# A change to a kernel

A Trainium2 kernel in raw Bass. Each change is traced through the code before it is run; then its result is given, and at the end why.

## The inputs

From the reference program:

~~~python
kernel_name = 'mk_decoder_postln_d1_seqx_r8_56c187'
~~~

The reference program's inputs, by name, type and shape:

~~~text
x: float32 [16, 128, 128]
ctx_1024: float32 [16, 128, 128]
L0_attn_W_Q: float32 [16, 64, 128]
L0_attn_b_Q: float32 [16, 64]
L0_attn_W_K: float32 [16, 64, 128]
L0_attn_b_K: float32 [16, 64]
L0_attn_W_V: float32 [16, 64, 128]
L0_attn_b_V: float32 [16, 64]
L0_attn_W_O: float32 [16, 128, 64]
L0_attn_b_O: float32 [128]
L0_xattn_Wq: float32 [1024, 128]
L0_xattn_bq: float32 [1024]
L0_xattn_Wk: float32 [1024, 128]
L0_xattn_bk: float32 [1024]
L0_xattn_Wv: float32 [1024, 128]
L0_xattn_bv: float32 [1024]
L0_xattn_Wo: float32 [128, 1024]
L0_xattn_bo: float32 [128]
L0_ffn_routing_token: float32 [128]
L0_ffn_light_gamma: float32 [128]
L0_ffn_light_w1: float32 [128, 64]
L0_ffn_light_b1: float32 [64]
L0_ffn_light_w2: float32 [64, 128]
L0_ffn_light_b2: float32 [128]
L0_ffn_heavy_gamma: float32 [128]
L0_ffn_heavy_w1: float32 [128, 512]
L0_ffn_heavy_b1: float32 [512]
L0_ffn_heavy_w2: float32 [512, 128]
L0_ffn_heavy_b2: float32 [128]
~~~

## The kernel

This version passes the check below. Parts that the changes do not touch are left out, as marked.

~~~python
from contextlib import ExitStack
import concourse.bass as bass
from concourse import mybir
B, T, D = 16, 128, 128
H, DH = 16, 64
HD = H * DH
NC = HD // 128
HALF = T // 2
IH, J, K = 2, 4, 8
FH, FL = 512, 64
NF = FH // 128 + 1
GB = 4
BANK = 512
EPS = 1e-5
NG = B // GB
def build(nc, x_nat, x_t, ctx_t, w_qk, w_v, w_o, b_qk, b_v, b_o,
          w2_q, w2_k, w2_v, w2_o, b2_q, b2_k, b2_v, b2_o,
          w_up, g_light, g_heavy, w_down, w_down_light, b_up, bd_light, bd_heavy,
          ident_in, perm_in, mask_in, out):
    fp32 = mybir.dt.float32
    fp32r = mybir.dt.float32r
    ALU = mybir.AluOpType
    ACT = mybir.ActivationFunctionType
    AX = mybir.AxisListType
    ctx = ExitStack()
    with ctx:
        def sb(name, shape, dtype=fp32):
            return ctx.enter_context(nc.sbuf_tensor(name, shape, dtype))
        def sem(name):
            return ctx.enter_context(nc.semaphore(name))
# ... lines 31 to 64 left out
        row_sum = sb("row_sum", [T, H])
        row_inv = sb("row_inv", [T, H])
# ... lines 67 to 80 left out
        s2 = sb("s2", [128, IH * K * H])
# ... lines 82 to 84 left out
        pb = sb("pb", [128, IH * J * 2 * K * H])
        ot2 = sb("ot2", [128, K * H * 8])
        t2 = sb("t2", [T, D])
        st2 = sb("st2", [T, 6])
# ... lines 89 to 104 left out
        rs3 = sb("rs3", [T, GB])
        wqk, wv, wk2, wv2 = pb, pt, ot2, v2
        ps = ctx.enter_context(nc.psum_tensor("ps", [128, 8 * BANK], fp32))
        def bank(n, cols=BANK, banks=1):
            return ps[:, n * BANK:n * BANK + (banks - 1) * BANK + cols]
        T_BANK = [7, 0, 1, 6]
        V_BANK = [7, 0]
        PV_BANK = [1, 6]
        S_BANK = [7, 0, 1, 6]
        V2, O, PT2, X1T, PV2, Q2, O2, S2 = [2, 3], 4, 5, 2, [3, 4], [5, 2], 3, 4
        BLOCK_BANKS = {"A": [4, 5, 2, 3], "B": [2, 3, 4, 5], "C": [2, 3, 4, 5], "D": [2, 3, 4, 5],
                       "E": [2, 3, 4, 5], "F": [2, 3, 4, 5]}
        def dve_count(group, blk, r):
            return 8 * group + 2 * "ABCD".index(blk) + r + 1
        def k2_dve_count(group, blk, r):
            return 4 * group + 2 * "EF".index(blk) + r + 1
        def k2_act_count(group, blk, r):
            return 4 * group + 2 * "EF".index(blk) + r - 1
        def k2_half(c, h2, pp, kt2, src):
            return (kt2[64 * pp:64 * pp + 64, :].rearrange("p (b g t) -> p b g t", b=GB, g=H)[:, :, 2 * c + h2, :],
                    src.rearrange("p (b e t) -> p b e t", b=GB, e=2)[64 * h2:64 * h2 + 64, :, pp, :])
        def act_count(group, blk, r):
            return 8 * group + 2 * "ABCD".index(blk) + r - 1
        H_BANK, X2T_BANK, Y_BANK = [0, 1], 6, 7
        in_xres = [sem(f"in_xres{i}") for i in range(2)]
        in_xg, in_cg = sem("in_xg"), sem("in_cg")
        in_wqk = [sem(f"in_wqk{i}") for i in range(4)]
        in_bqk = sem("in_bqk")
        in_wv = sem("in_wv")
        in_ident = sem("in_ident")
        in_bv = sem("in_bv")
        in_wo = sem("in_wo")
        in_bo = sem("in_bo")
        in_perm = sem("in_perm")
# ... lines 139 to 150 left out
        mm_qk, mm_v, mm_s, mm_t, mm_pv, mm_o = (sem(n) for n in ("mm_qk", "mm_v", "mm_s", "mm_t", "mm_pv", "mm_o"))
        mm_x1t, mm_k2, mm_q2, mm_v2, mm_s2 = (sem(n) for n in ("mm_x1t", "mm_k2", "mm_q2", "mm_v2", "mm_s2"))
        mm_pt2, mm_pv2, mm_o2, mm_x2t = (sem(n) for n in ("mm_pt2", "mm_pv2", "mm_o2", "mm_x2t"))
        mm_h, mm_y = sem("mm_h"), sem("mm_y")
        qk_by_dve, qk_by_act = sem("qk_by_dve"), sem("qk_by_act")
        v_ready, max_ready, exp_ready = (sem(n) for n in ("v_ready", "max_ready", "exp_ready"))
        inv_ready, p_ready, pt_ready, ot_ready = (sem(n) for n in ("inv_ready", "p_ready", "pt_ready", "ot_ready"))
        xres_ready, sum1_ready, stats1_ready, mv1_ready = (sem(n) for n in ("xres_ready", "sum1_ready", "stats1_ready", "mv1_ready"))
        ve1_ready, rs1_ready, x1_ready, x1b_ready, x1t_ready = (sem(n) for n in ("ve1_ready", "rs1_ready", "x1_ready", "x1b_ready", "x1t_ready"))
        k2_by_dve, k2_by_act = sem("k2_by_dve"), sem("k2_by_act")
        q2_ready, v2s_ready, s2_ready = (sem(n) for n in ("q2_ready", "v2s_ready", "s2_ready"))
        mx2_ready, sub2_ready, exp2_ready, sum2_ready, inv2_ready, p2_ready = (
            sem(n) for n in ("mx2_ready", "sub2_ready", "exp2_ready", "sum2_ready", "inv2_ready", "p2_ready"))
        pb_ready, ot2_ready = sem("pb_ready"), sem("ot2_ready")
        sum2x_ready, stats2_ready, mv2_ready, ve2_ready, rs2_ready = (
            sem(n) for n in ("sum2x_ready", "stats2_ready", "mv2_ready", "ve2_ready", "rs2_ready"))
        x2_ready, ss_ready, ssm_ready, rn_ready, xn_ready, xnt_ready, x2b_ready = (
            sem(n) for n in ("x2_ready", "ss_ready", "ssm_ready", "rn_ready", "xn_ready", "xnt_ready", "x2b_ready"))
        zeroed, half_set, bq_scaled, wup_scaled, bd_summed = (sem(n) for n in ("zeroed", "half_set", "bq_scaled", "wup_scaled", "bd_summed"))
        ht_ready, y_read, stats3_ready, mv3_ready, ve3_ready, rs3_ready, out_ready = (
            sem(n) for n in ("ht_ready", "y_read", "stats3_ready", "mv3_ready", "ve3_ready", "rs3_ready", "out_ready"))
        block = ctx.enter_context(nc.Block())
        FIRST_LOOPED, LAST_LOOPED, LAST = 3, 14, B + 1
        def run_steps(eng, step):
            for s in range(FIRST_LOOPED):
                step(s, s // 2, s // GB, s % GB, s < B, 1 <= s <= B, s >= 2)
            with eng.Fori(0, (LAST_LOOPED + 1 - FIRST_LOOPED) // GB) as i:
                for n in range(FIRST_LOOPED, FIRST_LOOPED + GB):
                    step(GB * i + n, GB // 2 * i + n // 2, i + n // GB, n % GB, True, True, True)
            for s in range(LAST_LOOPED + 1, LAST):
                step(s, s // 2, s // GB, s % GB, s < B, 1 <= s <= B, s >= 2)
        SPLITS = ([(wqk, wqk_hi, wqk_lo, u, in_wqk[u]) for u in range(4)] + [(wv, wv_hi, wv_lo, u, in_wv) for u in range(2)] +
# ... lines 183 to 185 left out
        def _(sp):
            sp.dma_start(xg[:], x_t[0]).then_inc(in_xg, 16)
            for u in range(4):
                sp.dma_start(wqk[:, u * BANK:(u + 1) * BANK], w_qk[:, u * BANK:(u + 1) * BANK]).then_inc(in_wqk[u], 16)
            sp.dma_start(wv[:, 0:HD], w_v).then_inc(in_wv, 16)
            sp.dma_start(cg[:], ctx_t[0]).then_inc(in_cg, 16)
# ... lines 192 to 195 left out
            sp.dma_start(wo2[:], w2_o).then_inc(in_wo2, 16)
            def step(s, h, g, phase, a, bc, d):
                b_par = 1 - phase % 2
                if phase == 3 and not isinstance(s, int):
# ... lines 200 to 202 left out
                    sp.dma_start(cg[:], ctx_t[bass.ds(g + 1, 1)].rearrange("g p t -> p (g t)")).then_inc(in_cg, 16)
                if a and bc and not (isinstance(s, int) and s == B - 1):
                    sp.wait_ge(sum1_ready, s)
                    sp.dma_start(xres[b_par][:], x_nat[bass.ds(s + 1, 1)].rearrange("b p t -> p (b t)")).then_inc(in_xres[b_par], 16)
                if bc:
                    if d:
                        sp.wait_ge(mm_pv2, 2 * s - 2)
                    else:
                        sp.wait_ge(v2s_ready, 2 * s)
# ... lines 212 to 227 left out
        def _(pool):
# ... lines 229 to 234 left out
            for tile, src in ((bdl_row[:], bd_light.partition_broadcast(128)), (bdh_row[:], bd_heavy.partition_broadcast(128)),
                              (gam[:, 0:1], g_light), (gam[:, 1:2], g_heavy), (wup[:], w_up),
                              (wdn[:], w_down), (wdl[:], w_down_light), (bup[:], b_up)):
                pool.dma_start(tile, src).then_inc(in_ffn, 16)
            pool.wait_ge(in_bo, 16)
            pool.wait_ge(in_ffn, 8 * 16)
# ... lines 241 to 243 left out
            pool.wait_ge(in_bo2, 16)
            s2v = s2[:].rearrange("p (i g) -> p i g", g=H)
            def softmax2(s):
                pool.wait_ge(mx2_ready, s - 1)
                nc.gpsimd.tensor_tensor(s2v, s2v, mx2[:].unsqueeze(2).to_broadcast([128, IH * K, H]),
                                        ALU.subtract).then_inc(sub2_ready, 1)
                pool.wait_ge(inv2_ready, s - 1)
                nc.gpsimd.tensor_tensor(s2v, s2v, inv2[:].unsqueeze(2).to_broadcast([128, IH * K, H]),
                                        ALU.mult).then_inc(p2_ready, 1)
            def rstd2(s):
                pool.wait_ge(mv2_ready, s - 1)
                nc.gpsimd.tensor_tensor(ve2[:], mv2[:, 1:2], eps[:, 0:1], ALU.add).then_inc(ve2_ready, 1)
                pool.wait_ge(ve2_ready, s - 1)
                nc.gpsimd.tensor_tensor(rs2[:], ve2[:], minus_half[:, 0:1], ALU.pow).then_inc(rs2_ready, 1)
            def rms2(s):
                pool.wait_ge(ssm_ready, s - 1)
                nc.gpsimd.tensor_tensor(rn[:], ssm[:], minus_half[:, 0:1], ALU.pow).then_inc(rn_ready, 1)
                nc.gpsimd.tensor_tensor(x2b[:, bass.ds((s - 2) * D, D)], x2[:], bdl_row[:], ALU.add).then_inc(x2b_ready, 1)
            def step(s, h, g, phase, a, bc, d):
# ... lines 263 to 266 left out
                if d:
                    softmax2(s)
                if bc:
                    pool.wait_ge(mv1_ready, s)
                    nc.gpsimd.tensor_tensor(ve1[:], mv1[:, 1:2], eps[:, 0:1], ALU.add).then_inc(ve1_ready, 1)
                    pool.wait_ge(ve1_ready, s)
                    nc.gpsimd.tensor_tensor(rs1[:], ve1[:], minus_half[:, 0:1], ALU.pow).then_inc(rs1_ready, 1)
                    pool.wait_ge(x1_ready, s)
                    nc.gpsimd.tensor_tensor(x1b[b_par][:], x1[:], bo2_row[:], ALU.add).then_inc(x1b_ready, 1)
                for half in range(2):
                    if a:
                        pool.wait_ge(inv_ready, 2 * s + half + 1)
                        ph = p[:, half * 8 * T:(half + 1) * 8 * T].rearrange("q (h k) -> q h k", h=8)
                        nc.gpsimd.tensor_tensor(ph, ph, row_inv[:, 8 * half:8 * half + 8].unsqueeze(2).to_broadcast([T, 8, T]),
                                                ALU.mult).then_inc(p_ready, 1)
                    if d and half == 0:
                        rstd2(s)
                if d:
                    rms2(s)
            run_steps(pool, step)
            for g in range(B // GB):
                if g == 0:
                    softmax2(LAST)
                if g == 2:
                    rstd2(LAST)
                    rms2(LAST)
                pool.wait_ge(mv3_ready, g + 1)
                nc.gpsimd.tensor_tensor(ve3[:], mv3[:].rearrange("p (b m) -> p b m", m=2)[:, :, 1], eps[:], ALU.add).then_inc(ve3_ready, 1)
                pool.wait_ge(ve3_ready, g + 1)
                nc.gpsimd.tensor_tensor(rs3[:], ve3[:], minus_half[:], ALU.pow).then_inc(rs3_ready, 1)
        @block.scalar
        def _(act):
            for tile, src, s_in in ((bqk[:], b_qk, in_bqk), (xres[0][:], x_nat[0], in_xres[0]), (ident[:], ident_in, in_ident),
                                    (bv[:], b_v, in_bv), (perm[:], perm_in, in_perm), (bk2[:], b2_k, in_bqk2),
                                    (bq2[:], b2_q, in_bqk2), (mask[:], mask_in, in_mask), (xres[1][:], x_nat[1], in_xres[1])):
                act.dma_start(tile, src).then_inc(s_in, 16)
            def split_hi(n):
                tile, hi, _, u, loaded = SPLITS[n]
                act.wait_ge(loaded, 16)
                nc.scalar.activation(hi[:, u * BANK:(u + 1) * BANK], tile[:, u * BANK:(u + 1) * BANK], ACT.Copy).then_inc(w_hi, 1)
            def x_high(group):
                act.wait_ge(in_xg, 16 * group + 16)
                nc.scalar.activation(xg_hi[:], xg[:], ACT.Copy).then_inc(x_hi, 1)
            def c_high(group):
                act.wait_ge(in_cg, 16 * group + 16)
                nc.scalar.activation(cg_hi[:], cg[:], ACT.Copy).then_inc(c_hi, 1)
            def qk_out(group, blk):
                for r in (2, 3):
                    u = 4 * "ABCD".index(blk) + r
                    dst = (qt if u < NC else kt)[:, (u % NC) * GB * T:(u % NC + 1) * GB * T]
                    act.wait_ge(mm_qk, 16 * group + u + 1)
                    nc.scalar.activation(dst, bank(BLOCK_BANKS[blk][r]), ACT.Identity, bias=bqk[:, u:u + 1],
                                         scale=DH ** -0.5 if u < NC else 1.0).then_inc(qk_by_act, 1)
            def k2_out(group, blk):
                for r in (2, 3):
                    c = 4 * "EF".index(blk) + r
                    act.wait_ge(mm_k2, 8 * group + c + 1)
                    for h2 in range(2):
                        for pp in range(2):
                            dst, src = k2_half(c, h2, pp, kt2, bank(BLOCK_BANKS[blk][r]))
                            last = nc.scalar.activation(dst, src, ACT.Identity, bias=bk2[64 * h2:64 * h2 + 64, c:c + 1])
                    last.then_inc(k2_by_act, 1)
            def exp2(s):
                act.wait_ge(sub2_ready, s - 1)
                nc.scalar.activation(s2[:], s2[:], ACT.Exp, scale=DH ** -0.5).then_inc(exp2_ready, 1)
            def regrouped(s, ih):
                act.wait_ge(mm_pv2, 2 * (s - 2) + ih + 1)
                nc.scalar.activation(
                    ot2[:].rearrange("p (k h e) -> p k h e", k=K, h=H)[:, :, :, ih * J:(ih + 1) * J].rearrange("p k h j -> p j k h"),
                    bank(PV2[ih]).rearrange("p (j k h) -> p j k h", j=J, k=K), ACT.Copy).then_inc(ot2_ready, 1)
            def normed_x2(s):
                act.wait_ge(rn_ready, s - 1)
                nc.scalar.activation(xn[:], x2[:], ACT.Copy, scale=rn[:, 0:1]).then_inc(xn_ready, 1)
            def x2_transposed(s, where):
                act.wait_ge(mm_x2t, s - 1)
                nc.scalar.activation(xnt[:, bass.ds((s - 2) * T, T)], bank(where, T), ACT.Copy).then_inc(xnt_ready, 1)
            def step(s, h, g, phase, a, bc, d):
                par, b_par = phase % 2, 1 - phase % 2
                def transposed(u):
                    act.wait_ge(mm_t, 4 * s - 4 + u + 1)
                    nc.scalar.activation(pt[:, u * BANK:(u + 1) * BANK], bank(T_BANK[u]), ACT.Copy).then_inc(pt_ready, 1)
                def exponentials(q):
                    act.wait_ge(max_ready, 4 * s + q + 1)
                    for pos in range(4):
                        hd = 8 * (q // 2) + 2 * pos + q % 2
                        last = nc.scalar.activation(p[:, hd * T:(hd + 1) * T], bank(S_BANK[q])[:, pos * T:(pos + 1) * T], ACT.Exp,
                                                    bias=neg_max[:, hd:hd + 1], accum_out=row_sum[:, hd:hd + 1])
                    last.then_inc(exp_ready, 1)
                static = isinstance(s, int)
                if static and s == 0:
                    x_high(0)
                    split_hi(0)
                    split_hi(1)
                    act.wait_ge(bq_scaled, 1)
                    qk_out(0, "A")
                    split_hi(2)
                    qk_out(0, "B")
                    split_hi(3)
                if bc:
                    transposed(0)
                    transposed(1)
                if phase == 0 and a:
                    qk_out(g, "C")
                if static and s == 0:
                    split_hi(4)
                    split_hi(5)
                if bc:
                    transposed(2)
                    transposed(3)
# ... lines 376 to 378 left out
                    qk_out(g, "D")
                if phase == 1 and a:
                    k2_out(g, "F")
                if static and s == 0:
                    c_high(0)
                    split_hi(6)
                    split_hi(7)
                if a:
                    for u in range(2):
                        act.wait_ge(mm_v, 2 * s + u + 1)
                        nc.scalar.activation(v[par][:, u * BANK:(u + 1) * BANK], bank(V_BANK[u]), ACT.Copy).then_inc(v_ready, 1)
                if not static or s > 2:
                    x2_transposed(s - 1, V_BANK[0])
                if a:
                    exponentials(0)
                if phase == 0 and bc and a:
                    act.wait_ge(mm_v2, 2 * s)
                    c_high(g)
                if bc:
                    act.wait_ge(mm_x1t, s)
                    nc.scalar.activation(x1t[:], bank(X1T, T), ACT.Copy).then_inc(x1t_ready, 1)
                if a:
                    exponentials(1)
                if phase == 3 and not static:
                    act.wait_ge(mm_v, 2 * s + 2)
                    x_high(g + 1)
                if a:
                    exponentials(2)
                if d:
                    regrouped(s, 0)
                if a:
                    exponentials(3)
                if d:
                    regrouped(s, 1)
                if phase == 3 and not static:
                    qk_out(g + 1, "A")
                if static and s == 0:
                    split_hi(8)
                    split_hi(9)
                if bc:
                    act.wait_ge(mm_s2, s)
                    sp2 = bank(S2, BANK, 2).rearrange("p (i g j) -> p i g j", g=H, j=J)
                    for j in range(J):
                        last = nc.scalar.activation(s2[32 * j:32 * j + 32, :].rearrange("p (i g) -> p i g", g=H),
                                                    sp2[32 * j:32 * j + 32, :, :, j], ACT.Copy)
                    last.then_inc(s2_ready, 1)
                if d:
                    normed_x2(s)
                if phase == 3 and not static:
                    qk_out(g + 1, "B")
                if phase == 0 and a:
                    if static and s == 0:
                        act.wait_ge(in_bqk2, 32)
                    k2_out(g, "E")
            run_steps(act, step)
            act.wait_ge(in_ffn, 8 * 16)
            for g in range(B // GB):
                if g == 0:
                    exp2(LAST)
                    x2_transposed(LAST - 1, X2T_BANK)
                if g == 1:
                    regrouped(LAST, 0)
                    regrouped(LAST, 1)
                if g == 3:
                    normed_x2(LAST)
                    x2_transposed(LAST, X2T_BANK)
                for c in range(NF):
                    m = 128 if c < NF - 1 else FL
                    act.wait_ge(mm_h, NF * g + c + 1)
                    nc.scalar.activation(ht[c][0:m, :], bank(H_BANK[(NF * g + c) % 2])[0:m, :], ACT.Gelu,
                                         bias=bup[0:m, c:c + 1]).then_inc(ht_ready, 1)
        @block.vector
        def _(dve):
            dve.wait_ge(in_bqk, 16)
            nc.vector.tensor_scalar(bqk[:, 0:NC], bqk[:, 0:NC], DH ** -0.5, None, ALU.mult).then_inc(bq_scaled, 1)
            dve.wait_ge(bq_scaled, 1)
            s2v = s2[:].rearrange("p (i g) -> p i g", g=H)
            def split_lo(n):
                tile, hi, lo, u, _ = SPLITS[n]
                cols = slice(u * BANK, (u + 1) * BANK)
                dve.wait_ge(w_hi, n + 1)
                nc.vector.tensor_tensor(lo[:, cols], tile[:, cols], hi[:, cols].bitcast(fp32), ALU.subtract).then_inc(w_lo, 1)
            def x_low(group):
                dve.wait_ge(x_hi, group + 1)
                nc.vector.tensor_tensor(xg_lo[:], xg[:], xg_hi[:].bitcast(fp32), ALU.subtract).then_inc(x_lo, 1)
            def c_low(group):
                dve.wait_ge(c_hi, group + 1)
                nc.vector.tensor_tensor(cg_lo[:], cg[:], cg_hi[:].bitcast(fp32), ALU.subtract).then_inc(c_lo, 1)
            def qk_out(group, blk):
                for r in (0, 1):
                    u = 4 * "ABCD".index(blk) + r
                    dst = (qt if u < NC else kt)[:, (u % NC) * GB * T:(u % NC + 1) * GB * T]
                    dve.wait_ge(mm_qk, 16 * group + u + 1)
                    nc.vector.tensor_scalar(dst, bank(BLOCK_BANKS[blk][r]), DH ** -0.5 if u < NC else 1.0, bqk[:, u:u + 1],
                                            ALU.mult, ALU.add).then_inc(qk_by_dve, 1)
            def k2_out(group, blk):
                for r in (0, 1):
                    c = 4 * "EF".index(blk) + r
                    dve.wait_ge(mm_k2, 8 * group + c + 1)
                    for h2 in range(2):
                        for pp in range(2):
                            dst, src = k2_half(c, h2, pp, kt2, bank(BLOCK_BANKS[blk][r]))
                            last = nc.vector.tensor_scalar(dst, src, bk2[64 * h2:64 * h2 + 64, c:c + 1], None, ALU.add)
                    last.then_inc(k2_by_dve, 1)
            def max2(s):
                dve.wait_ge(s2_ready, s - 1)
                nc.vector.reduce_max(mx2[:], s2v, AX.X).then_inc(mx2_ready, 1)
            def sums2(s):
                dve.wait_ge(exp2_ready, s - 1)
                nc.vector.reduce_sum(sum2[:], s2v, AX.X).then_inc(sum2_ready, 1)
                dve.wait_ge(sum2_ready, s - 1)
                nc.vector.reciprocal(inv2[:], sum2[:]).then_inc(inv2_ready, 1)
            def block_diagonal(s, ih):
                dve.wait_ge(mm_pt2, s - 1)
                o = pb[:, ih * 1024:(ih + 1) * 1024].rearrange("p (q k h) -> p q k h", q=2 * J, k=K)
                i = bank(PT2)[:, ih * 128:(ih + 1) * 128].rearrange("p (q h) -> p q h", h=H)
                nc.vector.tensor_tensor(o, i.unsqueeze(2).to_broadcast([128, 2 * J, K, H]),
                                        mask[:].unsqueeze(1).unsqueeze(3).to_broadcast([128, 2 * J, K, H]),
                                        ALU.mult).then_inc(pb_ready, 1)
            def stats2(s, par):
                dve.wait_ge(mm_o2, s - 1)
                dve.wait_ge(x1b_ready, s - 1)
                nc.vector.tensor_tensor(t2[:], bank(O2, D), x1b[par][:], ALU.add).then_inc(sum2x_ready, 1)
                dve.wait_ge(sum2x_ready, s - 1)
                nc.vector.bn_stats(st2[:], t2[:]).then_inc(stats2_ready, 1)
                dve.wait_ge(bq_scaled, 1)
                dve.wait_ge(stats2_ready, s - 1)
                nc.vector.bn_aggr(mv2[:], st2[:]).then_inc(mv2_ready, 1)
            def x2_out(s):
                dve.wait_ge(rs2_ready, s - 1)
                nc.vector.tensor_scalar(x2[:], t2[:], mv2[:, 0:1], rs2[:, 0:1], ALU.subtract, ALU.mult).then_inc(x2_ready, 1)
                dve.wait_ge(x2_ready, s - 1)
                nc.vector.tensor_tensor_reduce(out=sq[:], in0=x2[:], in1=x2[:], scale=1.0, scalar=0.0,
                                               op0=ALU.mult, op1=ALU.add, accum_out=ss[:, 0:1]).then_inc(ss_ready, 1)
                dve.wait_ge(ss_ready, s - 1)
                nc.vector.tensor_scalar(ssm[:], ss[:], 1e-24, None, ALU.max).then_inc(ssm_ready, 1)
            def step(s, h, g, phase, a, bc, d):
                par, b_par = phase % 2, 1 - phase % 2
                static = isinstance(s, int)
                def q2_out(u):
                    dve.wait_ge(mm_q2, 2 * s - 2 + u + 1)
                    src = bank(Q2[u]).rearrange("p (c e t) -> p c e t", c=4, e=2)
                    for h2 in range(2):
                        rows = slice(64 * h2, 64 * h2 + 64)
                        for pp in range(2):
                            o = qb[64 * pp:64 * pp + 64, :].rearrange("p (t e h) -> p t e h", e=2, h=H)[:, :, pp, 8 * u + h2:8 * u + 8:2]
                            last = nc.vector.tensor_tensor(o, src[rows, :, pp, :].rearrange("p c t -> p t c"),
                                                           bq2[rows, 4 * u:4 * u + 4].unsqueeze(1).to_broadcast([64, HALF, 4]), ALU.add)
                    last.then_inc(q2_ready, 1)
                def score_max(q):
                    first = 8 * (q // 2) + q % 2
                    dve.wait_ge(mm_s, 4 * s + q + 1)
                    nc.vector.reduce_max(neg_max[:, first:first + 7:2], bank(S_BANK[q]).rearrange("p (h k) -> p h k", h=4),
                                         AX.X, negate=True).then_inc(max_ready, 1)
# ... lines 533 to 553 left out
                if static and s == 0:
                    c_low(0)
                    split_lo(6)
                    split_lo(7)
                if bc:
                    if static and s == 1:
                        dve.wait_ge(in_bv, 16)
                    for u in range(2):
                        dve.wait_ge(mm_pv, 2 * s - 2 + u + 1)
                        nc.vector.tensor_tensor(ot[:, u * BANK:(u + 1) * BANK].rearrange("p (c t) -> p c t", c=4),
                                                bank(PV_BANK[u]).rearrange("p (c t) -> p c t", c=4),
                                                bv[:, 4 * u:4 * u + 4].unsqueeze(2).to_broadcast([128, 4, T]),
# ... lines 566 to 570 left out
                    for u in range(2):
                        dve.wait_ge(mm_v2, 2 * s - 2 + u + 1)
                        nc.vector.tensor_tensor(v2s[:, u * BANK:(u + 1) * BANK], bank(V2[u]),
                                                bv2_row[:, u * BANK:(u + 1) * BANK], ALU.add).then_inc(v2s_ready, 1)
                    dve.wait_ge(mm_o, s)
                    dve.wait_ge(xres_ready, s)
                    nc.vector.tensor_tensor(t1[:], bank(O, D), xres[b_par][:], ALU.add).then_inc(sum1_ready, 1)
                    dve.wait_ge(sum1_ready, s)
                    nc.vector.bn_stats(st1[:], t1[:]).then_inc(stats1_ready, 1)
                    dve.wait_ge(bq_scaled, 1)
                    dve.wait_ge(stats1_ready, s)
                    nc.vector.bn_aggr(mv1[:], st1[:]).then_inc(mv1_ready, 1)
                if d:
                    dve.wait_ge(in_mask, 16)
                    block_diagonal(s, 0)
                if bc:
                    dve.wait_ge(rs1_ready, s)
                    nc.vector.tensor_scalar(x1[:], t1[:], mv1[:, 0:1], rs1[:, 0:1], ALU.subtract, ALU.mult).then_inc(x1_ready, 1)
                if a:
                    score_max(0)
                    score_max(1)
                if d:
                    block_diagonal(s, 1)
                if a:
                    score_max(2)
                    score_max(3)
                if phase == 3 and not static:
                    x_low(g + 1)
                if phase == 0 and a and bc:
                    c_low(g)
                if bc:
                    if static and s == 1:
                        dve.wait_ge(zeroed, 1)
                        dve.wait_ge(in_bqk2, 32)
                    q2_out(0)
                if a:
                    dve.wait_ge(exp_ready, 4 * s + 2)
                    nc.vector.reciprocal(row_inv[:, 0:8], row_sum[:, 0:8]).then_inc(inv_ready, 1)
                if bc:
                    q2_out(1)
                if d:
                    stats2(s, par)
                if phase == 3 and not static:
                    qk_out(g + 1, "A")
                if d:
                    x2_out(s)
                if a:
                    dve.wait_ge(exp_ready, 4 * s + 4)
                    nc.vector.reciprocal(row_inv[:, 8:16], row_sum[:, 8:16]).then_inc(inv_ready, 1)
                if static and s == 0:
                    split_lo(8)
                    split_lo(9)
                    dve.wait_ge(in_bqk2, 32)
                if phase == 0 and a:
                    k2_out(g, "E")
                if phase == 3 and not static:
                    qk_out(g + 1, "B")
                if static and s == 1:
                    dve.wait_ge(in_ffn, 8 * 16)
                    nc.vector.tensor_scalar(wup[:, 0:FH], wup[:, 0:FH], gam[:, 1:2], D ** 0.5, ALU.mult, ALU.mult).then_inc(wup_scaled, 1)
                    nc.vector.tensor_scalar(wup[:, FH:FH + FL], wup[:, FH:FH + FL], gam[:, 0:1], D ** 0.5, ALU.mult, ALU.mult).then_inc(wup_scaled, 1)
            run_steps(dve, step)
            def norm3(g):
                t3v = t3[:].rearrange("p (b d) -> p b d", b=GB)
                dve.wait_ge(x2b_ready, GB * (g + 1))
                dve.wait_ge(mm_y, g + 1)
                if g:
                    dve.wait_ge(out_ready, g)
                nc.vector.tensor_tensor(t3[:], bank(Y_BANK), x2b[:, g * (GB * D):(g + 1) * (GB * D)], ALU.add).then_inc(y_read, 1)
                dve.wait_ge(y_read, g + 1)
                for bb in range(GB):
                    last = nc.vector.bn_stats(st3[:, 6 * bb:6 * bb + 6], t3v[:, bb, :])
                last.then_inc(stats3_ready, 1)
                dve.wait_ge(stats3_ready, g + 1)
                for bb in range(GB):
                    last = nc.vector.bn_aggr(mv3[:, 2 * bb:2 * bb + 2], st3[:, 6 * bb:6 * bb + 6])
                last.then_inc(mv3_ready, 1)
                dve.wait_ge(rs3_ready, g + 1)
                for bb in range(GB):
                    col = (g * GB + bb) * D
                    last = nc.vector.tensor_scalar(x2b[:, col:col + D], t3v[:, bb, :], mv3[:, 2 * bb:2 * bb + 1],
                                                   rs3[:, bb:bb + 1], ALU.subtract, ALU.mult)
                last.then_inc(out_ready, 1)
            max2(LAST)
            sums2(LAST)
            block_diagonal(LAST, 0)
            block_diagonal(LAST, 1)
            norm3(0)
            norm3(1)
            stats2(LAST, LAST % 2)
            x2_out(LAST)
            norm3(2)
            norm3(3)
        @block.tensor
        def _(pe):
            def product3(out_cols, w_hi_cols, w_lo_cols, m_hi, m_lo):
                nc.tensor.matmul(out_cols, w_hi_cols, m_hi, start=True, stop=False)
                nc.tensor.matmul(out_cols, w_hi_cols, m_lo, start=False, stop=False)
                return nc.tensor.matmul(out_cols, w_lo_cols, m_hi, start=False, stop=True)
            def project_qk(group, blk, before):
                for r in range(4):
                    u = 4 * "ABCD".index(blk) + r
                    before(r)
                    cols = slice(u * 128, (u + 1) * 128)
                    product3(bank(BLOCK_BANKS[blk][r]), wqk_hi[:, cols], wqk_lo[:, cols], xg_hi[:], xg_lo[:]).then_inc(mm_qk, 1)
            def project_k2(group, blk, before):
                for r in range(4):
                    c = 4 * "EF".index(blk) + r
                    before(r)
                    cols = slice(c * 128, (c + 1) * 128)
                    product3(bank(BLOCK_BANKS[blk][r]), wk2_hi[:, cols], wk2_lo[:, cols], cg_hi[:], cg_lo[:]).then_inc(mm_k2, 1)
            def transpose_p2(s):
                pe.wait_ge(p2_ready, s - 1)
                for ih in range(IH):
                    last = nc.tensor.transpose(bank(PT2)[:, ih * 128:(ih + 1) * 128], s2[:, ih * 128:(ih + 1) * 128], ident[:])
                last.then_inc(mm_pt2, 1)
            def weighted_v2(s, ih):
                pe.wait_ge(pb_ready, 2 * (s - 2) + ih + 1)
                for q in range(2 * J):
                    pp = q % 2
                    last = nc.tensor.matmul(bank(PV2[ih])[64 * pp:64 * pp + 64, (q // 2) * 128:(q // 2 + 1) * 128],
                                            v2[:, (q * IH + ih) * DH:(q * IH + ih + 1) * DH],
                                            pb[:, (ih * 2 * J + q) * 128:(ih * 2 * J + q + 1) * 128], start=True, stop=True)
                last.then_inc(mm_pv2, 1)
            def project_o2(s):
                pe.wait_ge(ot2_ready, 2 * (s - 2) + 2)
                for k in range(K):
                    last = nc.tensor.matmul(bank(O2, D), ot2[:, k * 128:(k + 1) * 128], wo2[:, k * D:(k + 1) * D],
                                            start=k == 0, stop=k == K - 1)
                last.then_inc(mm_o2, 1)
            def transpose_x2(s, where):
                pe.wait_ge(xn_ready, s - 1)
                nc.tensor.transpose(bank(where, T), xn[:], ident[:]).then_inc(mm_x2t, 1)
            def step(s, h, g, phase, a, bc, d):
                par, b_par = phase % 2, 1 - phase % 2
                static = isinstance(s, int)
                late = not static or s > 2
                def read(r, before):
                    group, blk = before
                    if r < 2:
                        pe.wait_ge(qk_by_dve, dve_count(group, blk, r))
                    else:
                        pe.wait_ge(qk_by_act, act_count(group, blk, r))
                def read_k2(r, blk):
                    if r < 2:
                        pe.wait_ge(k2_by_dve, k2_dve_count(g, blk, r))
                    else:
                        pe.wait_ge(k2_by_act, k2_act_count(g, blk, r))
                def ring_wait(r):
                    if phase == 0 and a:
                        read(r, (g, "D"))
                    elif phase == 1 and a:
                        read_k2(r, "F")
                    elif r == 2:
                        pe.wait_ge(s2_ready, s - 1)
                def transpose_p(u):
                    if u % 2 == 0:
                        pe.wait_ge(p_ready, 2 * s - 2 + u // 2 + 1)
                    for i in range(4):
                        hd = 4 * u + i
                        last = nc.tensor.transpose(bank(T_BANK[u])[:, i * T:(i + 1) * T], p[:, hd * T:(hd + 1) * T], ident[:])
                    last.then_inc(mm_t, 1)
                if static and s == 0:
                    pe.wait_ge(x_lo, 1)
                    pe.wait_ge(w_lo, WQK_SPLIT[0])
                    project_qk(0, "A", lambda r: None)
# ... lines 737 to 739 left out
                if static and s == 1:
                    pe.wait_ge(in_ident, 16)
                if bc:
                    transpose_p(0)
                    transpose_p(1)
                if phase == 0 and a:
                    project_qk(g, "C", lambda r: read(r, (g, "B")))
                    if static and s == 0:
                        pe.wait_ge(w_lo, WQK_SPLIT[3])
                if bc:
                    transpose_p(2)
                    transpose_p(3)
# ... lines 752 to 755 left out
                if a:
                    if static and s == 0:
                        pe.wait_ge(w_lo, WV_SPLIT)
                    if bc:
                        pe.wait_ge(pt_ready, 4 * s - 4 + 2)
                    own = slice(phase * T, (phase + 1) * T)
                    for u in range(2):
                        cols = slice(u * BANK, (u + 1) * BANK)
                        nc.tensor.matmul(bank(V_BANK[u]), xg_lo[:, own], wv_hi[:, cols], start=True, stop=False)
                        nc.tensor.matmul(bank(V_BANK[u]), xg_hi[:, own], wv_hi[:, cols], start=False, stop=False)
# ... lines 766 to 823 left out
                def project_q2(u):
                    for c in range(4):
                        last = nc.tensor.matmul(bank(Q2[u])[:, c * T:(c + 1) * T],
                                                wq2[:, (4 * u + c) * 128:(4 * u + c + 1) * 128], x1t[:], start=True, stop=True)
                    last.then_inc(mm_q2, 1)
# ... lines 829 to 832 left out
                if bc:
                    if static and s == 1:
                        pe.wait_ge(in_wq2, 16)
                    if d:
                        pe.wait_ge(pb_ready, 2 * (s - 2) + 2)
                    pe.wait_ge(x1t_ready, s)
                    project_q2(0)
# ... lines 840 to 847 left out
                if phase == 3 and not static:
                    pe.wait_ge(x_lo, g + 2)
                    after = [lambda: None, lambda: pe.wait_ge(q2_ready, 2 * s - 1), lambda: pe.wait_ge(q2_ready, 2 * s),
                             lambda: pe.wait_ge(sum2x_ready, s - 1)]
                    project_qk(g + 1, "A", lambda r: after[r]())
                    read(0, (g + 1, "A"))
                    read(1, (g + 1, "A"))
                if bc:
# ... lines 856 to 860 left out
                    for i in range(IH * K):
                        last = nc.tensor.matmul(bank(S2, BANK, 2)[:, i * H * J:(i + 1) * H * J],
                                                qb[:, i * 128:(i + 1) * 128],
                                                kt2[:].rearrange("p (b g t) -> p b g t", b=GB, g=H)[:, (phase - 1) % GB, :, J * i:J * i + J], start=True, stop=True)
                    last.then_inc(mm_s2, 1)
                if phase == 3 and not static:
                    project_qk(g + 1, "B", lambda r: read(r + 2, (g + 1, "A")) if r < 2 else pe.wait_ge(s2_ready, s))
                if phase == 0 and a:
                    if static and s == 0:
                        pe.wait_ge(w_lo, WK2_SPLIT)
                    pe.wait_ge(c_lo, g + 1)
                    def before_e(r):
                        if static and s == 0:
                            read(r, (0, "D"))
                        elif r == 1:
                            pe.wait_ge(sum2x_ready, s - 1)
                        elif r >= 2:
                            pe.wait_ge(s2_ready, s)
                    project_k2(g, "E", before_e)
            run_steps(pe, step)
            def up(g, c):
                m = 128 if c < NF - 1 else FL
                nc.tensor.matmul(bank(H_BANK[(NF * g + c) % 2])[0:m, :], wup[:, c * 128:c * 128 + m],
                                 xnt[:, g * (GB * T):(g + 1) * (GB * T)], start=True, stop=True).then_inc(mm_h, 1)
            def down(g, c):
                m = 128 if c < NF - 1 else FL
                pe.wait_ge(ht_ready, NF * g + c + 1)
                if c == 0 and g:
                    pe.wait_ge(y_read, g)
                for bb in range(GB):
                    w = wdn[:, c * D:(c + 1) * D] if c < NF - 1 else wdl[:]
                    last = nc.tensor.matmul(bank(Y_BANK)[:, bb * D:(bb + 1) * D], ht[c][0:m, bb * T:(bb + 1) * T], w,
                                            start=c == 0 and bb == 0, stop=c == NF - 1, skip_group_check=True)
                return last
# ... lines 895 to 915 left out
def kernel(x, ctx_1024, L0_attn_W_Q, L0_attn_b_Q, L0_attn_W_K, L0_attn_b_K, L0_attn_W_V, L0_attn_b_V, L0_attn_W_O,
# ... lines 917 to 922 left out
    def a(z):
        return np.ascontiguousarray(np.asarray(z))
    def chunks(z):
        return a(np.asarray(z).reshape(-1, 128).T)
# ... lines 927 to 967 left out
    args = {n: nc.dram_tensor(n, z.shape, mybir.dt.from_np(z.dtype), kind="ExternalInput").ap() for n, z in arrays.items()}
    out = nc.dram_tensor("out", (B, T, D), mybir.dt.float32, kind="ExternalOutput").ap()
# ... lines 970 to 973 left out
~~~

## The check

Each version is built for the chip and then run in the instruction-level simulator with its race detector on. The run must end, and the outputs must be finite and agree with the reference within bounds. A version can fail by a data race, a semaphore race, a deadlock, NaN or inf, wrong values, a read of memory that it has not written, or a refusal by the build. The simulator fills memory that was never written with NaN and refuses most reads of bytes that still belong to an earlier tile. The race detector takes semaphore waits and drains, with what follows from them, as order. Queue order serves between TensorE's matmuls and transposes, except in the row-tile case below; on another engine it does not order a compute instruction's write after an earlier compute instruction's read, whatever the distance. It also counts as data races, when nothing orders them, two engines on one PSUM bank and 32-partition quadrant, reads included; two matmuls from different row tiles of one tiling mode into one bank and quadrant; and two Pool instructions in which different Q7 cores both read or both write the same 16 partitions, the cores being counted from each operand's start partition. A wait on an engine's compute instruction covers its earlier compute instructions. Most reads of SBUF or PSUM bytes last written under another tensor's name are refused, padding included.

## Change 1, to the kernel above

~~~diff
--- before.py
+++ after.py
@@ -123,6 +123,9 @@
         def k2_half(c, h2, pp, kt2, src):
             return (kt2[64 * pp:64 * pp + 64, :].rearrange("p (b g t) -> p b g t", b=GB, g=H)[:, :, 2 * c + h2, :],
                     src.rearrange("p (b e t) -> p b e t", b=GB, e=2)[64 * h2:64 * h2 + 64, :, pp, :])
+        def ot2_half(ih):
+            return (ot2[:].rearrange("p (k h e) -> p k h e", k=K, h=H)[:, :, :, ih * J:(ih + 1) * J].rearrange("p k h j -> p j k h"),
+                    bank(PV2[ih]).rearrange("p (j k h) -> p j k h", j=J, k=K))
         def act_count(group, blk, r):
             return 8 * group + 2 * "ABCD".index(blk) + r - 1
         H_BANK, X2T_BANK, Y_BANK = [0, 1], 6, 7
@@ -161,7 +164,7 @@
         q2_ready, v2s_ready, s2_ready = (sem(n) for n in ("q2_ready", "v2s_ready", "s2_ready"))
         mx2_ready, sub2_ready, exp2_ready, sum2_ready, inv2_ready, p2_ready = (
             sem(n) for n in ("mx2_ready", "sub2_ready", "exp2_ready", "sum2_ready", "inv2_ready", "p2_ready"))
-        pb_ready, ot2_ready = sem("pb_ready"), sem("ot2_ready")
+        pb_ready, ot2_by_act, ot2_by_dve = sem("pb_ready"), sem("ot2_by_act"), sem("ot2_by_dve")
         sum2x_ready, stats2_ready, mv2_ready, ve2_ready, rs2_ready = (
             sem(n) for n in ("sum2x_ready", "stats2_ready", "mv2_ready", "ve2_ready", "rs2_ready"))
         x2_ready, ss_ready, ssm_ready, rn_ready, xn_ready, xnt_ready, x2b_ready = (
@@ -279,9 +282,8 @@
                         ph = p[:, half * 8 * T:(half + 1) * 8 * T].rearrange("q (h k) -> q h k", h=8)
                         nc.gpsimd.tensor_tensor(ph, ph, row_inv[:, 8 * half:8 * half + 8].unsqueeze(2).to_broadcast([T, 8, T]),
                                                 ALU.mult).then_inc(p_ready, 1)
-                    if d and half == 0:
-                        rstd2(s)
-                if d:
+                if d:
+                    rstd2(s)
                     rms2(s)
             run_steps(pool, step)
             for g in range(B // GB):
@@ -329,11 +331,10 @@
             def exp2(s):
                 act.wait_ge(sub2_ready, s - 1)
                 nc.scalar.activation(s2[:], s2[:], ACT.Exp, scale=DH ** -0.5).then_inc(exp2_ready, 1)
-            def regrouped(s, ih):
-                act.wait_ge(mm_pv2, 2 * (s - 2) + ih + 1)
-                nc.scalar.activation(
-                    ot2[:].rearrange("p (k h e) -> p k h e", k=K, h=H)[:, :, :, ih * J:(ih + 1) * J].rearrange("p k h j -> p j k h"),
-                    bank(PV2[ih]).rearrange("p (j k h) -> p j k h", j=J, k=K), ACT.Copy).then_inc(ot2_ready, 1)
+            def regrouped(s):
+                act.wait_ge(mm_pv2, 2 * (s - 2) + 1)
+                dst, src = ot2_half(0)
+                nc.scalar.activation(dst, src, ACT.Copy).then_inc(ot2_by_act, 1)
             def normed_x2(s):
                 act.wait_ge(rn_ready, s - 1)
                 nc.scalar.activation(xn[:], x2[:], ACT.Copy, scale=rn[:, 0:1]).then_inc(xn_ready, 1)
@@ -388,6 +389,7 @@
                         act.wait_ge(mm_v, 2 * s + u + 1)
                         nc.scalar.activation(v[par][:, u * BANK:(u + 1) * BANK], bank(V_BANK[u]), ACT.Copy).then_inc(v_ready, 1)
                 if not static or s > 2:
+                    normed_x2(s - 1)
                     x2_transposed(s - 1, V_BANK[0])
                 if a:
                     exponentials(0)
@@ -402,28 +404,16 @@
                 if phase == 3 and not static:
                     act.wait_ge(mm_v, 2 * s + 2)
                     x_high(g + 1)
+                if d:
+                    regrouped(s)
                 if a:
                     exponentials(2)
-                if d:
-                    regrouped(s, 0)
-                if a:
                     exponentials(3)
-                if d:
-                    regrouped(s, 1)
                 if phase == 3 and not static:
                     qk_out(g + 1, "A")
                 if static and s == 0:
                     split_hi(8)
                     split_hi(9)
-                if bc:
-                    act.wait_ge(mm_s2, s)
-                    sp2 = bank(S2, BANK, 2).rearrange("p (i g j) -> p i g j", g=H, j=J)
-                    for j in range(J):
-                        last = nc.scalar.activation(s2[32 * j:32 * j + 32, :].rearrange("p (i g) -> p i g", g=H),
-                                                    sp2[32 * j:32 * j + 32, :, :, j], ACT.Copy)
-                    last.then_inc(s2_ready, 1)
-                if d:
-                    normed_x2(s)
                 if phase == 3 and not static:
                     qk_out(g + 1, "B")
                 if phase == 0 and a:
@@ -435,10 +425,10 @@
             for g in range(B // GB):
                 if g == 0:
                     exp2(LAST)
+                    normed_x2(LAST - 1)
                     x2_transposed(LAST - 1, X2T_BANK)
                 if g == 1:
-                    regrouped(LAST, 0)
-                    regrouped(LAST, 1)
+                    regrouped(LAST)
                 if g == 3:
                     normed_x2(LAST)
                     x2_transposed(LAST, X2T_BANK)
@@ -480,6 +470,10 @@
                             dst, src = k2_half(c, h2, pp, kt2, bank(BLOCK_BANKS[blk][r]))
                             last = nc.vector.tensor_scalar(dst, src, bk2[64 * h2:64 * h2 + 64, c:c + 1], None, ALU.add)
                     last.then_inc(k2_by_dve, 1)
+            def regrouped(s):
+                dve.wait_ge(mm_pv2, 2 * (s - 2) + 2)
+                dst, src = ot2_half(1)
+                nc.vector.tensor_copy(dst, src).then_inc(ot2_by_dve, 1)
             def max2(s):
                 dve.wait_ge(s2_ready, s - 1)
                 nc.vector.reduce_max(mx2[:], s2v, AX.X).then_inc(mx2_ready, 1)
@@ -583,11 +577,12 @@
                 if d:
                     dve.wait_ge(in_mask, 16)
                     block_diagonal(s, 0)
+                if a:
+                    score_max(0)
                 if bc:
                     dve.wait_ge(rs1_ready, s)
                     nc.vector.tensor_scalar(x1[:], t1[:], mv1[:, 0:1], rs1[:, 0:1], ALU.subtract, ALU.mult).then_inc(x1_ready, 1)
                 if a:
-                    score_max(0)
                     score_max(1)
                 if d:
                     block_diagonal(s, 1)
@@ -606,17 +601,26 @@
                 if a:
                     dve.wait_ge(exp_ready, 4 * s + 2)
                     nc.vector.reciprocal(row_inv[:, 0:8], row_sum[:, 0:8]).then_inc(inv_ready, 1)
+                if d:
+                    regrouped(s)
                 if bc:
                     q2_out(1)
+                if a:
+                    dve.wait_ge(exp_ready, 4 * s + 4)
+                    nc.vector.reciprocal(row_inv[:, 8:16], row_sum[:, 8:16]).then_inc(inv_ready, 1)
                 if d:
                     stats2(s, par)
                 if phase == 3 and not static:
                     qk_out(g + 1, "A")
                 if d:
                     x2_out(s)
-                if a:
-                    dve.wait_ge(exp_ready, 4 * s + 4)
-                    nc.vector.reciprocal(row_inv[:, 8:16], row_sum[:, 8:16]).then_inc(inv_ready, 1)
+                if bc:
+                    dve.wait_ge(mm_s2, s)
+                    sp2 = bank(S2, BANK, 2).rearrange("p (i g j) -> p i g j", g=H, j=J)
+                    for j in range(J):
+                        last = nc.vector.tensor_copy(s2[32 * j:32 * j + 32, :].rearrange("p (i g) -> p i g", g=H),
+                                                    sp2[32 * j:32 * j + 32, :, :, j])
+                    last.then_inc(s2_ready, 1)
                 if static and s == 0:
                     split_lo(8)
                     split_lo(9)
@@ -656,6 +660,7 @@
             block_diagonal(LAST, 0)
             block_diagonal(LAST, 1)
             norm3(0)
+            regrouped(LAST)
             norm3(1)
             stats2(LAST, LAST % 2)
             x2_out(LAST)
@@ -693,7 +698,8 @@
                                             pb[:, (ih * 2 * J + q) * 128:(ih * 2 * J + q + 1) * 128], start=True, stop=True)
                 last.then_inc(mm_pv2, 1)
             def project_o2(s):
-                pe.wait_ge(ot2_ready, 2 * (s - 2) + 2)
+                pe.wait_ge(ot2_by_act, s - 1)
+                pe.wait_ge(ot2_by_dve, s - 1)
                 for k in range(K):
                     last = nc.tensor.matmul(bank(O2, D), ot2[:, k * 128:(k + 1) * 128], wo2[:, k * D:(k + 1) * D],
                                             start=k == 0, stop=k == K - 1)
~~~

### Trace

1. Hunks in order.
- `ot2_half(ih)`: names the regroup views of `ot2` and bank `PV2[ih]` (3, 4).
- `ot2_ready` is split into `ot2_by_act` and `ot2_by_dve`.
- Pool: `rstd2(s)` moves from between the two `p` halves to after both.
- ACT: `regrouped(s)` does half 0 only and runs before `exponentials(2)`. The copy of S2 (banks 4, 5) into `s2` leaves. `normed_x2(s-1)` moves to the next step, before `x2_transposed(s - 1, ...)`; the tail changes likewise.
- DVE: new `regrouped` (half 1). `score_max(0)` goes before x1. The second `row_inv` reciprocal goes before `stats2`. The S2 copy comes after `x2_out`. Tail: `regrouped(LAST)` after `norm3(0)`.
- PE: `project_o2` waits for both semaphores at `s - 1`.

2. Counts. At s=2, ACT waits `mm_pv2` 1, DVE waits 2, and PE needs 1 and 1. At s=10: 17, 18, and 9 and 9. At LAST=17: 31, 32, and 16 and 16. Each engine increments once for every s from 2 to 17, so the counts agree. `xn_ready`: steps 3 to 16 run `normed_x2` for 2 to 15, and the tail runs 16 and 17, sixteen in all. `s2_ready` still gets one increment per s from 1 to 16.

3. Operand legality. `nc.vector.tensor_copy(dst, src)` has one PSUM input and an fp32 SBUF output, three free dims [4, 8, 16]. The S2 copy reads 32-partition rows starting at 32j on both sides; 1024 columns as (16, 16, 4) fit `s2` of 256 columns. All are legal for VectorE.

4. Can the two regroup writers collide in `ot2`? ACT writes e 0..3 and DVE e 4..7 of each group of eight, so the bytes are disjoint. The earlier reader is `project_o2(s-1)`, earlier on PE than the matmul that raises `mm_pv2`; both writers wait on that. The `wk2` alias of `ot2` was read by the splits before `w_lo` let PE start K2, so those reads are behind the same chain.

5. PSUM at the regroup. Bank 3 is read by ACT while bank 4 is written by PE or read by DVE: separate banks. `project_o2` writes bank 3 after both waits, and the S2 matmuls write bank 4 later on PE. Phase 3 "A" r=0 writes bank 4 with no wait of its own; its safety needs `project_o2` to precede it, and lines 840 to 847 are left out.

6. `s2` overwritten by DVE. Former readers are DVE `max2` and `sums2`, ACT exp, Pool subtract and multiply, and PE `transpose_p2`. DVE's `block_diagonal` waits `mm_pt2` s-1 earlier in the step, which is behind all of them. The next reader, `max2(s+1)`, waits `s2_ready` s. At s=1 there is no earlier user of the softmax. PE reuse of banks 4, 5 waits `s2_ready` in "B" r≥2, "E" r≥2 and `ring_wait(2)`.

7. `x2` and `rn` now have a late reader, `normed_x2(s-1)` in ACT step s. Does `x2_out(s)` overwrite `x2` under it? For s ≤ 15 DVE first waits `exp_ready` 4s+4, after the ACT read. At s=16, `a` is false, but `q2_out` waits `mm_q2`, PE waits `x1t_ready` 16, and ACT issues that copy after `normed_x2(15)`. In the tail `norm3(0)` waits `mm_y` 1, behind the Gelu, behind `normed_x2(16)`. `rn` is rewritten only after `x2_out`. `xn` is rewritten after the `mm_x2t` wait of the previous `x2_transposed`.

8. Deadlock, phase 3. DVE: `exp_ready` 4s+2, `regrouped`, `q2_out(1)`, `exp_ready` 4s+4, `stats2`, "A", `x2_out`, S2 copy, "B". ACT: exponentials 0, 1, `x_high`, `regrouped`, exponentials 2, 3, "A", "B". ACT's regroup needs PV2, which needs `pb_ready`, raised earlier. PE "A" r=3 needs `sum2x_ready`, for which DVE needs exponentials 3, before ACT's "A". Pool's `rstd2` now follows half 1, whose `inv_ready` 2s+2 DVE raises before `stats2`; without that move `x2_out` would have hung. PE "B" r≥2 needs `s2_ready` s, raised before DVE waits for "B". No cycle.

9. Phase 0: DVE copies S2 before `k2_out(g,"E")`; PE "E" r=1 needs `sum2x_ready` and r≥2 `s2_ready`, all earlier on DVE. No cycle.

10. Small buffers. `row_inv[:, 8:16]` is rewritten at step s after DVE waited `rs1_ready` s, later on Pool than the half-1 multiply of s-1. `neg_max` is rewritten after `exp_ready` 4(s-1)+4. `x1` moves behind `score_max(0)`, which only adds a wait; `mm_s` does not need this step's `x1` on any printed line.

11. Did a removed order protect bank 3? `stats2(s-1)` reads O2 in bank 3, and V2[1] writes bank 3 in step s. In phase 0 `read(1, ...)` and in phase 1 `read_k2` wait on later DVE work. In phases 2 and 3 `ring_wait` waits only at r==2. Before, `p_ready` 2s followed `rstd2(s-1)`, and ACT's `pt_ready` followed `normed_x2(s-1)`; both implied the read. Both are gone: `inv_ready` 2s is raised before `stats2(s-1)`, and `normed_x2(s-1)` follows the V copies. What remains includes `s2_ready` s-1 (now after `stats2(s-1)` on DVE), `p2_ready` s-1, and `xn_ready` s-2 in `transpose_x2(s-1)`. Any of these before the V2 matmuls closes it. The PE lines from 766 to 823 are left out, so whether one precedes V2 is not shown. This stays open from s=3 onward.

12. PE tail: DVE regroups LAST after `norm3(0)`, which needs `mm_y` 1. A hang would need `project_o2(LAST)` before the last `down(0, ...)`. ACT's half-0 regroup sits after all group-0 Gelu, consistent with a later place; lines 895 to 915 are left out.

13. Weighing. The printed chains close for `s2`, `ot2`, `x2` and `xn`, and for the phase-3 ring but for the place of `project_o2`, and the moves of the reciprocal and `rstd2` match each other. The riskiest new access is DVE's S2 copy over `s2`, closed by `dve.wait_ge(mm_pt2, s - 1)`. The main open risk is bank 3 between `stats2(s-1)` and V2, a data race if no covering wait precedes it on PE; a tail hang comes second. The printed lines show no certain fault, so a pass is forecast with moderate confidence.

Verdict before the run: it passes the check (chance of passing: 62 in 100).

### Result

The version failed with a data race.

~~~text
PsumBankConflict: PSUM bank conflict (core 0): PE WRITE(ps) and the earlier DVE READ(ps) both use PSUM bank 3, partitions 0-31, and nothing orders them: the earlier instruction is DVE instruction #100 and engine PE is only synchronized with DVE instructions through #99.
Prior Instruction I-1451 : DVE TensorTensor wait:S[x1b_ready]>=1 out=[dt.float32@t2_set:[[128, 128], [1, 128]]] in=[dt.float32@ps_set+1536:[[4096, 128], [1, 128]], dt.float32@x1b0_set:[[128, 128], [1, 128]]] op=AluOpType.add  update:S[sum2x_ready]++1
Current Instruction I-2616 :  PE Matmult out=[dt.float32@ps_set+1536:[[4096, 128], [1, 512]]] in=[dt.float32r@wv2_hi_set+512:[[1024, 128], [1, 512]], dt.float32r@cg_lo_set+256:[[512, 128], [1, 128]]] start_tensor_calc=True stop_tensor_calc=False tile_size=(128, 128) tile_position=(0, 0) 
~~~

## Trying a fix

Step 11 found this: PE's V2[1] matmul writes bank 3 at s=3 (`cg_lo` offset 256), while DVE #100 is `stats2(2)` (`x1b_ready` 1). PE is ordered only through #99. A direct `sum2x_ready` wait at s - 2 before V2 supplies the missing order.

~~~diff
--- before.py
+++ after.py
@@ -756,4 +756,6 @@
                     transpose_p(2)
                     transpose_p(3)
+                    if late:
+                        pe.wait_ge(sum2x_ready, s - 2)
                 if phase == 0 and a:
                     project_qk(g, "D", lambda r: read(r, (g, "C")))
~~~

At s=3 the wait asks for 1, which `stats2(2)` supplies; at s=16 it asks for 14. V2 likely follows `transpose_p(3)`, since `ring_wait` lets it follow block D. DVE reaches `stats2(s-1)` without step s work from PE, and `stats2(s)` needs later PE work, so neither a deadlock nor a semaphore race appears. A tail fault hidden until now is the main remaining risk. Chance of passing: 86 in 100.

The patched version passed the check.

The pass confirms that the bank 3 race is gone and that the added wait causes no deadlock; the patched version was not run on a chip. The place of V2 after `transpose_p(3)` was a guess at left-out lines. The wait also holds the V projection, which uses banks 7 and 0, an overlap given up, and repeats order already present in phases 0 and 1 while `a` is true.

## Why change 1 failed

The rule that decides comes from the check: two engines on one PSUM bank and quadrant need an order, reads included. Before the change, Pool's `mv2_ready` wait ahead of its half-1 multiply, and the late reciprocal, made `p_ready` imply the read, and `normed_x2(s-1)` ahead of the next step's `pt_ready` did so too. The change moves all three, so PE at s=3 reaches the V2[1] write with nothing that orders it after the read in `stats2(2)`. The Trainium skill's PSUM page says the hardware does not arbitrate, and colliding reads mostly get wrong data; a chip is exposed whenever the two overlap.

The trace in hindsight. Step 11 found the pair and the lost orders, then left the matter open, and step 13 forecast a pass although no printed line supplied a covering wait. At s=3 the only wait in `ring_wait` is at `r == 2`, which is not the ring place of bank 3. Whether another wait stood in the left-out lines could not be read from the page; the message shows that none ordered this pair. Step 11 also overlooks s=16, which is phase 0 with `a` false: there `ring_wait(1)` does not reach `read(1, ...)` and waits for nothing.

Step 8 is false where it says that `x2_out` would have hung without the move of `rstd2`. In the old place `rstd2` needs only `mv2_ready` from `stats2`, and DVE does not wait there for Pool's second multiply. Keeping it there would have kept the order through `p_ready`.

The tail hang of step 13 does not occur: the patched version keeps that tail and ends in the simulator.

To carry over. When a change moves a wait or an access across an increment on its engine's queue, list every reuse of a buffer or PSUM bank that relied on that increment implying the earlier access, and find another order for each in every phase, by a wait of its own or by a chain of waits, here for V2 in bank 3 in phases 2 and 3 and at s=16.
